# A change to a kernel

A Trainium2 kernel in raw Bass. Each change is traced through the code before it is run; then its result is given, and at the end why.

## The inputs

The reference program's inputs, by name, type and shape:

~~~text
x: float32 [16, 64, 128, 128]
L0_conv_spec_w1_r: float32 [64, 64, 16, 16]
L0_conv_spec_w1_i: float32 [64, 64, 16, 16]
L0_conv_spec_w2_r: float32 [64, 64, 16, 16]
L0_conv_spec_w2_i: float32 [64, 64, 16, 16]
L0_conv_conv_w: float32 [64, 64]
L0_conv_conv_b: float32 [64]
L0_conv_k1_base: float32 [64, 64]
L0_conv_k1_spline: float32 [64, 64, 8]
L0_conv_k1_scaler: float32 [64, 64]
L0_conv_k2_base: float32 [64, 64]
L0_conv_k2_spline: float32 [64, 64, 8]
L0_conv_k2_scaler: float32 [64, 64]
~~~

## The kernel

This version passes the check below. Parts that the changes do not touch are left out, as marked.

~~~python
from contextlib import ExitStack
import numpy as np
import concourse.bass as bass
from concourse import mybir
F32 = mybir.dt.float32
ALU = mybir.AluOpType
ACT = mybir.ActivationFunctionType
AX = mybir.AxisListType
P = 128
B, C, H, W = 16, 64, 128, 128
G = 32
CG = C // G
MODES = 16
# ... lines 14 to 23 stand in the diff
N_GRP = C // CH_GRP
MIX_ROWS = 8
MIX_BUFS = 3
MIX_CHUNKS = 2 * MODES // MIX_ROWS
S_BANK = 8
PAIRS = B // 2
TN = 1024
TH = TN // W
TILES_PAIR = H * W // TN
TILES = PAIRS * TILES_PAIR
MM = 512
RING = 4
# ... lines 36 to 54 left out
        ("dft_h", dft_h), ("dft_w", dft_w), ("inv_h", inv_h), ("inv_w", inv_w),
        ("pick", pick), ("ident", np.eye(C)))}
def build(nc, x, w1_r, w1_i, w2_r, w2_i, conv_w, conv_b, k1_base, k1_spline, k1_scaler,
          k2_base, k2_spline, k2_scaler, dft_h, dft_w, inv_h, inv_w, pick, ident, out):
    modes_dram = nc.dram_tensor("modes_scratch", [2 * MODES, 2 * B, MODES * C], F32, kind="Internal").ap()
    rows_dram = nc.dram_tensor("rows_scratch", [B, H, 2 * MODES * C], F32, kind="Internal").ap()
# ... lines 61 to 72 stand in the diff
        x_loaded = keep.enter_context(nc.semaphore("x_loaded"))
        rows_loaded = keep.enter_context(nc.semaphore("rows_loaded"))
        inverse_rows(nc, locals())
        second_half(nc, locals())
def first_half(nc, t):
    with ExitStack() as ctx:
        def sb(name, shape):
            return ctx.enter_context(nc.sbuf_tensor(name, shape, F32))
# ... lines 81 to 85 left out
        with ExitStack() as inner:
            t["rs_signed"] = inner.enter_context(nc.sbuf_tensor("rs_signed", [P, 2, B], F32))
            t["mix_w"] = [inner.enter_context(nc.sbuf_tensor(f"mix_w{i}", [P, C, MIX_ROWS, MODES], F32))
                          for i in range(MIX_BUFS)]
            t["modes_doubled"] = [inner.enter_context(nc.semaphore(f"modes_doubled{i}")) for i in range(2)]
            t["mix_loaded"] = [inner.enter_context(nc.semaphore(f"mix_loaded{k}")) for k in range(MIX_CHUNKS)]
            statistics(nc, t)
            mix_modes(nc, t)
def load_mix_part(nc, t, k, part, o0, n_o):
    half, rows = k // (MODES // MIX_ROWS), k % (MODES // MIX_ROWS) * MIX_ROWS
    src = ((t["w1_r"], t["w1_i"]), (t["w2_r"], t["w2_i"]))[half][part]
    nc.sync.dma_start(t["mix_w"][k % MIX_BUFS][part * C:(part + 1) * C, bass.ds(o0, n_o)],
                      src[:, bass.ds(o0, n_o), rows:rows + MIX_ROWS, :]).then_inc(t["mix_loaded"][k], 16)
def place(j):
    if isinstance(j, int):
        return j // TILES_PAIR, j % TILES_PAIR, j % RING, j % 2
    return (j >> 4) & (PAIRS - 1), j & (TILES_PAIR - 1), j & (RING - 1), j & 1
# ... lines 103 to 105 left out
def load_tile(sp, t, where):
    pair, k, slot, par = where
    sp.dma_start(t["x_ring"][:, bass.ds(slot, 1), :].rearrange("p a n -> p (a n)"),
                 tile_in_dram(t["x"], pair, k)).then_inc(t["x_loaded"], 16)
    for i in range(2):
        src = t["rows_dram"].rearrange("(p i) (t h) (q o) -> p i t q h o", i=2, h=TH, o=C)
        src = src[bass.ds(pair, 1), i, bass.ds(k, 1), :, :, :].rearrange("p t q h o -> (p t q) h o")
        dst = t["rows_t"][i * 2 * MODES:(i + 1) * 2 * MODES, bass.ds(par, 1), :, i * C:(i + 1) * C]
        sp.dma_start(dst.rearrange("q a h o -> q (a h) o"), src).then_inc(t["rows_loaded"], 16)
def prepare_weights(nc, t):
    conv_blk, conv_bias, kan_w, inv_w_sb = t["conv_blk"], t["conv_bias"], t["kan_w"], t["inv_w_sb"]
    with ExitStack() as ctx:
        def sb(name, shape):
# ... lines 119 to 134 stand in the diff
        def _(sp):
# ... lines 136 to 143 stand in the diff
            for d in range(2):
                sp.dma_start(conv_bias[d * C:(d + 1) * C, :],
# ... lines 146 to 186 stand in the diff
                    pe.wait_ge(turn_kept, n - 1)
                nc.tensor.matmul(turned[n % 2][:], src.rearrange("o d i -> o (d i)"), eye[:],
                                 start=True, stop=True).then_inc(turn_done, 1)
def forward(nc, t):
    modes, stats = t["modes"], t["stats"]
    with ExitStack() as ctx:
        def sb(name, shape):
            return ctx.enter_context(nc.sbuf_tensor(name, shape, F32))
        def sem(name):
            return ctx.enter_context(nc.semaphore(name))
# ... lines 197 to 202 left out
        along_h = [ctx.enter_context(nc.psum_tensor(f"along_h{i}", [P, CH_GRP, NU], F32)) for i in range(4)]
        along_w = [ctx.enter_context(nc.psum_tensor(f"along_w{i}", [C, S_BANK, 2, 2 * MODES], F32)) for i in range(3)]
# ... lines 205 to 212 left out
        def _(sp):
            def load(par, b):
                for q in range(PARTS):
                    src = t["x"][b].rearrange("c h w -> h c w") if isinstance(b, int) else \
                        t["x"][bass.ds(b, 1)].rearrange("a c h w -> h (a c) w")
                    sp.dma_start(img[:, par, q * QC:(q + 1) * QC, :],
                                 src[:, q * QC:(q + 1) * QC, :]).then_inc(img_loaded[par][q], 16)
# ... lines 220 to 228 left out
        def _(dve):
            with dve.Fori(0, B // 2) as b2:
                for par in range(2):
                    b = 2 * b2 + par
                    for q in range(PARTS):
                        dve.wait_ge(img_loaded[par][q], 16 * (b2 + 1))
                        for g in range(q * QC // CG, (q + 1) * QC // CG):
                            ins = nc.vector.bn_stats(stats[:, bass.ds(b, 1), g, :],
                                                     img[:, par, CG * g:CG * (g + 1), :].rearrange("p c w -> p (c w)"))
                    dve.wait_ge(along_w_done, b + 1)
                    for i in range(3):
                        n = min(S_BANK, NS - S_BANK * i)
                        ins = nc.vector.tensor_copy(
                            modes[0:C, S_BANK * i:S_BANK * i + n, :, :, bass.ds(b, 1)].rearrange("p s g m b -> p (s g m) b"),
                            along_w[i][:, 0:n, :, :].rearrange("p s g (m b) -> p (s g m) b", b=1))
                    ins.then_inc(modes_kept, 1)
        @block.tensor
        def _(pe):
            pe.sem_inc(modes_kept, 1)
            pe.wait_ge(tables_loaded, 32)
            with pe.Fori(0, B // 2) as b2:
                for par in range(2):
                    b = 2 * b2 + par
                    for g in range(N_GRP):
# ... lines 253 to 255 left out
                        for c in range(CH_GRP):
                            ins = nc.tensor.matmul(along_h[g % 4][:, c, :], img[:, par, CH_GRP * g + c, :],
                                                   dft_h_sb[:], start=True, stop=True)
                        ins.then_inc(along_h_done, 1)
                    pe.wait_ge(freq_ready, N_GRP * b + (N_GRP + 4))
                    pe.wait_ge(modes_kept, b + 1)
                    for s in range(NS):
                        dst = along_w[s // S_BANK][:, s % S_BANK, :, :].rearrange("p g m -> p (g m)")
                        ins = nc.tensor.matmul(dst, freq[:, par, s, :], dft_w_sb[:, 0, :],
                                               start=True, stop=(s == 0))
                        if s > 0:
                            ins = nc.tensor.matmul(dst, freq[:, par, MODES + s, :], dft_w_sb[:, 1, :],
# ... lines 268 to 280 left out
def statistics(nc, t):
    modes, stats = t["modes"], t["stats"]
    conv_blk, conv_bias, pair_rs, pair_consts = t["conv_blk"], t["conv_bias"], t["pair_rs"], t["pair_consts"]
    with ExitStack() as ctx:
        def sb(name, shape):
            return ctx.enter_context(nc.sbuf_tensor(name, shape, F32))
        def sem(name):
            return ctx.enter_context(nc.semaphore(name))
# ... lines 289 to 299 left out
        doubled = sb("doubled", [P, B])
# ... lines 301 to 304 left out
        ps_mean = ctx.enter_context(nc.psum_tensor("ps_mean", [P, B, G], F32))
        ps_var = ctx.enter_context(nc.psum_tensor("ps_var", [P, B, G], F32))
# ... lines 307 to 313 left out
        def _(sp):
            sp.dma_start(pick_sb[:], t["pick"]).then_inc(pick_loaded, 16)
            for k, ss in enumerate((slice(0, S_BANK), slice(S_BANK, NS))):
                for part in range(2):
                    src = modes[0:C, ss, :, part * MODES:(part + 1) * MODES, :]
                    dst = modes[C:P, ss, :, (1 - part) * MODES:(2 - part) * MODES, :]
                    sp.dma_start(dst.rearrange("p s g k b -> p (s g) (k b)"),
                                 src.rearrange("p s g k b -> p (s g) (k b)")).then_inc(t["modes_doubled"][k], 16)
# ... lines 322 to 324 left out
        def _(pe):
            pe.wait_ge(set_up, 2)
            for eo in range(2):
                ins = nc.tensor.matmul(ps_mean[:], avg[:], stats[:, :, :, 3 * eo + 1], start=(eo == 0), stop=(eo == 1))
            ins.then_inc(mean_done, 1)
# ... lines 330 to 332 left out
            for eo in range(2):
                ins = nc.tensor.matmul(ps_var[:], avg_sq[:], dev_sq[:, eo], start=False, stop=(eo == 1))
            ins.then_inc(var_done, 1)
            pe.wait_ge(rm_ready, 1)
            nc.tensor.matmul(ps_bias[:], conv_blk[:], pair_rm[:], start=True, stop=True).then_inc(bias_done, 1)
# ... lines 338 to 342 left out
        def _(dve):
            links = [0]
            def link(ins):
                links[0] += 1
                ins.then_inc(chain, 1)
                dve.wait_ge(chain, links[0])
# ... lines 349 to 355 left out
            nc.vector.scalar_tensor_tensor(out=dev_sq[:], in0=dev[:], scalar=float(n_half), in1=dev[:],
                                           op0=ALU.mult, op1=ALU.mult).then_inc(dev_ready, 1)
            def pick_own(k, src, dst):
                link(nc.vector.tensor_tensor(picked[:, k], src[:], pick_sb[:].unsqueeze(1).to_broadcast([P, B, G]),
                                             ALU.mult))
                link(nc.vector.tensor_reduce(dst[:], picked[:, k], AX.X, ALU.add))
# ... lines 362 to 365 left out
            link(nc.vector.tensor_scalar(var[:], var[:], EPS, None, ALU.add))
            dve.sem_inc(var_ready, 1)
            dve.wait_ge(root_ready, 1)
            link(nc.vector.reciprocal(quot[:], root[:]))
            link(nc.vector.tensor_tensor(quot[:], quot[:], var[:], ALU.mult))
            link(nc.vector.tensor_tensor(doubled[:], quot[:], root[:], ALU.add))
            link(nc.vector.tensor_scalar(doubled[:], doubled[:], 0.5, None, ALU.mult))
            link(nc.vector.reciprocal(rs_c[:], doubled[:]))
            for half in range(2):
                rows = slice(half * C, (half + 1) * C)
                link(nc.vector.tensor_copy(pair_rs[rows, :], rs_c[rows, half:B:2]))
                link(nc.vector.tensor_copy(pair_mean[rows, :], mean_c[rows, half:B:2]))
            nc.vector.tensor_tensor(pair_rm[:], pair_rs[:], pair_mean[:], ALU.mult).then_inc(rm_ready, 1)
# ... lines 379 to 385 stand in the diff
            dve.wait_ge(t["modes_doubled"][0], 32)
            for half in range(2):
                rows = slice(half * C, (half + 1) * C)
                dc = modes[rows, 0, 0, half * MODES, :]
                link(nc.vector.scalar_tensor_tensor(out=dc, in0=mean_c[rows, :], scalar=-float(H * W), in1=dc,
                                                    op0=ALU.mult, op1=ALU.add))
def mix_modes(nc, t):
    modes, modes_dram, rs_signed = t["modes"], t["modes_dram"], t["rs_signed"]
    with ExitStack() as ctx:
        def sb(name, shape):
            return ctx.enter_context(nc.sbuf_tensor(name, shape, F32))
        def sem(name):
            return ctx.enter_context(nc.semaphore(name))
        normed = [sb(f"normed{i}", [P, MODES + 1, 2, B]) for i in range(2)]
        mixed = [sb(f"mixed{i}", [2 * B, MODES * C]) for i in range(2)]
        ps = [ctx.enter_context(nc.psum_tensor(f"mix_ps{i}", [C, 2, MM], F32)) for i in range(2)]
        cleared = sem("mix_cleared")
# ... lines 403 to 407 left out
        def _(dve):
            nc.vector.memset(normed[0][:, MODES, :, :], 0.0).then_inc(cleared, 1)
            nc.vector.memset(normed[1][:, MODES, :, :], 0.0).then_inc(cleared, 1)
            for quarter in range(4):
                half, x0 = quarter // 2, quarter % 2 * S_BANK
                if quarter == 1:
                    dve.wait_ge(t["modes_doubled"][1], 32)
                with dve.Fori(0, S_BANK // 2) as x2:
                    for u in range(2):
                        xx = 2 * x2 + (u + x0)
                        s = xx if half == 0 else xx * -1 + MODES
                        dve.wait_ge(mix_done, xx + (MODES * half + 1))
                        nc.vector.tensor_tensor(
# ... lines 421 to 423 left out
                            ALU.mult).then_inc(normed_ready, 1)
        @block.tensor
        def _(pe):
            pe.sem_inc(mix_done, 2)
            pe.wait_ge(cleared, 2)
            for k in range(MIX_CHUNKS):
                pe.wait_ge(t["mix_loaded"][k], 32 if k < 2 else 16 * MIX_ROWS)
                with pe.Fori(0, CHUNK) as x2:
                    for u in range(2):
# ... lines 433 to 435 left out
                        for ky in range(MODES):
                            ins = nc.tensor.matmul(
# ... lines 438 to 441 left out
                        ins.then_inc(mix_done, 1)
        @block.scalar
        def _(act):
            act.sem_inc(mix_kept, 2)
            act.sem_inc(stored[0], 16)
            act.sem_inc(stored[1], 16)
# ... lines 448 to 454 left out
        def _(sp):
            for k in range(MIX_CHUNKS):
                if MIX_BUFS <= k + 2 < MIX_CHUNKS:
                    sp.wait_ge(mix_done, MIX_ROWS * k + 2)
                with sp.Fori(0, CHUNK) as x2:
                    for u in range(2):
                        n = 2 * x2 + (u + MIX_ROWS * k)
                        sp.wait_ge(mix_kept, n + 3)
                        sp.dma_start(modes_dram[bass.ds(n, 1)].rearrange("a q f -> (a q) f"),
                                     mixed[u][:]).then_inc(stored[u], 16)
# ... lines 465 to 468 left out
def inverse_rows(nc, t):
    modes_dram, rows_dram = t["modes_dram"], t["rows_dram"]
    with ExitStack() as ctx:
        def sb(name, shape):
            return ctx.enter_context(nc.sbuf_tensor(name, shape, F32))
        def sem(name):
            return ctx.enter_context(nc.semaphore(name))
        K = 4 * MODES
        BANKS = 2 * MODES * C // MM
# ... lines 478 to 487 left out
        src = modes_dram.rearrange("k (q b) f -> (k q) b f", b=B)
        block = ctx.enter_context(nc.Block())
        @block.sync
        def _(sp):
# ... lines 492 to 522 left out
            for p in range(2):
                for u in range(2):
                    sp.wait_ge(rows_stored[p][u], 16 * (PAIRS // 2 + 1))
        @block.tensor
        def _(pe):
            pe.wait_ge(inv_h_loaded, 32)
            pe.wait_ge(inv_h_zero, 2)
            with pe.Fori(0, PAIRS // 2) as pair2:
                for p in range(2):
                    pair = 2 * pair2 + p
                    pe.wait_ge(spec_loaded[p], 32 * (pair2 + 1))
                    for k in range(BANKS):
                        for u in range(2):
                            pe.wait_ge(rows_kept[u], BANKS * pair + (k + 1))
                            part, cols = k // (BANKS // 2), k % (BANKS // 2) * MM
                            nc.tensor.matmul(ps[u][k][:], inv_h_sb[u][:, part, :], spec[p][:, cols:cols + MM],
                                             start=True, stop=True).then_inc(rows_done[u], 1)
        def keep(eng, u, copy):
            eng.sem_inc(rows_kept[u], BANKS)
            for p in range(2):
                eng.sem_inc(rows_stored[p][u], 16)
            with eng.Fori(0, PAIRS // 2) as pair2:
                for p in range(2):
                    eng.wait_ge(rows_stored[p][u], 16 * (pair2 + 1))
                    for k in range(BANKS):
                        eng.wait_ge(rows_done[u], 2 * BANKS * pair2 + (BANKS * p + k + 1))
                        copy(rows[p][u][:, k * MM:(k + 1) * MM], ps[u][k][:]).then_inc(rows_kept[u], 1)
        @block.scalar
        def _(act):
            keep(act, 0, lambda dst, src_: nc.scalar.activation(dst, src_, ACT.Copy))
        @block.vector
        def _(dve):
            for u in range(2):
                other = slice((1 - u) * K, (2 - u) * K)
                nc.vector.memset(inv_h_sb[u][other], 0.0).then_inc(inv_h_zero, 1)
# ... lines 558 to 565 stand in the diff
            return ctx.enter_context(nc.sbuf_tensor(name, shape, F32))
        def ps(name):
# ... lines 568 to 603 stand in the diff
        assert (LOOP1 - LOOP0) % 2 == 0
        def steps(eng, body):
            for i in range(first, LOOP0):
                body(i, i)
            with eng.Fori(0, (LOOP1 - LOOP0) // 2) as turn:
                for u in range(2):
# ... lines 610 to 632 stand in the diff
        block = ctx.enter_context(nc.Block())
        @block.sync
        def _(sp):
            def store(where):
                sp.dma_start(tile_in_dram(out, *where[:2]), act_out[:]).then_inc(out_stored, 16)
            for j in range(2, RING):
                sp.wait_ge(y_done, j)
                load_tile(sp, t, place(j))
            with sp.Fori(1, TILES - RING + 1) as i:
                stored, loaded = place(i - 1), place(i + (RING - 1))
                sp.wait_ge(x_added, 16 * i)
                store(stored)
                load_tile(sp, t, loaded)
            for j in range(TILES - RING, TILES):
                sp.wait_ge(x_added, 16 * (j + 1))
                store(place(j))
# ... lines 649 to 659 stand in the diff
                pair = j // TILES_PAIR if isinstance(j, int) else (j >> 4) & (PAIRS - 1)
                if like >= 2:
                    dve.wait_ge(y_done, j - 1)
                    dve.wait_ge(S_ready[0], j - 1)
# ... lines 664 to 776 stand in the diff
                pe.wait_ge(x_loaded, 16 * (j + 1))
                pe.wait_ge(rows_loaded, 32 * (j + 1))
                pe.wait_ge(conv_ready, j + 1)
                if not isinstance(j, int) or j > 0:
                    pe.wait_ge(S_ready[0], j)
                src = tile_of(x_ring, j)
                for n in range(TN // MM):
                    nc.tensor.matmul(y_ps[:, n * MM:(n + 1) * MM], conv_t[par][:], src[:, n * MM:(n + 1) * MM],
                                     start=True, stop=False, skip_group_check=True)
                    for h in range(n * MM // W, (n + 1) * MM // W):
                        ins = nc.tensor.matmul(y_ps[:, h * W:(h + 1) * W], rows[:, par, h, :], inv_w_sb[:],
# ... lines 788 to 819 stand in the diff
def kernel(**inputs):
    import numpy as _np
    import concourse.bacc as _bacc
    from concourse import mybir as _mybir
    from concourse.bass_utils import run_bass_kernel_spmd as _run
    nc = _bacc.Bacc("TRN2", target_bir_lowering=False, num_devices=1)
# ... lines 826 to 830 left out
    for name, a in tables().items():
# ... lines 832 to 837 left out
~~~

## The check

Each version is built for the chip and then run in the instruction-level simulator with its race detector on. The run must end, and the outputs must be finite and agree with the reference within bounds. A version can fail by a data race, a semaphore race, a deadlock, NaN or inf, wrong values, a read of memory that it has not written, or a refusal by the build. The simulator fills memory that was never written with NaN and refuses most reads of bytes that still belong to an earlier tile. The race detector takes semaphore waits and drains, with what follows from them, as order. Queue order serves between TensorE's matmuls and transposes, except in the row-tile case below; on another engine it does not order a compute instruction's write after an earlier compute instruction's read, whatever the distance. It also counts as data races, when nothing orders them, two engines on one PSUM bank and 32-partition quadrant, reads included; two matmuls from different row tiles of one tiling mode into one bank and quadrant; and two Pool instructions in which different Q7 cores both read or both write the same 16 partitions, the cores being counted from each operand's start partition. A wait on an engine's compute instruction covers its earlier compute instructions. Most reads of SBUF or PSUM bytes last written under another tensor's name are refused, padding included.

## Change 1, to the kernel above

~~~diff
--- before.py
+++ after.py
@@ -14,10 +14,12 @@
 EPS = 1e-5
 ORDER, GRID = 3, 5
 KNOT = 2.0 / GRID
-XSCALE = 1.0 / KNOT
-XSHIFT = (1.0 + ORDER * KNOT) / KNOT
 NB = GRID + ORDER
-NF = 1 + NB
+EDGE = (NB + ORDER) * KNOT / 2
+KNOTS = [(k + 0.5) * KNOT for k in range(NB // 2 + 1)]
+NK = len(KNOTS)
+F_SILU, F_X, F_ABS, F_CUBES, F_SQUARE, F_CUBE = 0, 1, 2, 3, 3 + 2 * NK, 4 + 2 * NK
+NF = 5 + 2 * NK
 NS = MODES + 1
 NU = 2 * MODES + 1
 CH_GRP = 8
@@ -61,12 +63,13 @@
     with ExitStack() as keep:
         def held(name, shape):
             return keep.enter_context(nc.sbuf_tensor(name, shape, F32))
-        kan_w = [held(f"kan_w{l}", [P, NF, P]) for l in range(2)]
+        kan_b = [held(f"kan_b{l}", [P, 1]) for l in range(2)]
+        kan_w = [held(f"kan_w{l}", [P, NF, C]) for l in range(2)]
         conv_blk = held("conv_blk", [P, P])
         conv_bias = held("conv_bias", [P, 1])
         inv_w_sb = held("inv_w_sb", [P // 2, W])
         pair_rs = held("pair_rs", [P, PAIRS])
-        pair_consts = held("pair_consts", [P, PAIRS, 3])
+        pair_consts = held("pair_consts", [P, PAIRS, 2])
         first_half(nc, locals())
         x_ring = held("x_ring", [P, RING, TN])
         rows_t = held("rows_t", [P // 2, 2, TH, P])
@@ -119,16 +122,21 @@
             return ctx.enter_context(nc.sbuf_tensor(name, shape, F32))
         def sem(name):
             return ctx.enter_context(nc.semaphore(name))
+        PAD = ORDER + 1
         spline = [sb(f"spline{l}", [C, C, NB]) for l in range(2)]
         scaler = [sb(f"scaler{l}", [C, C]) for l in range(2)]
+        padded = [sb(f"padded{l}", [C, C, NB + 2 * PAD]) for l in range(2)]
+        diff = [[sb(f"diff{l}{k}", [C, C, NB + 2 * PAD - 1 - k]) for k in range(PAD)] for l in range(2)]
+        inner = [sb(f"inner{l}", [C, 4, C]) for l in range(2)]
+        both = [sb(f"both{l}", [C, NK, C]) for l in range(2)]
+        sums = [sb(f"sums{l}", [C, 3, C]) for l in range(2)]
         mats = [sb(f"mats{l}", [C, NF, 2, C]) for l in range(2)]
         conv_nat = sb("conv_nat", [C, 2, C])
         eye = sb("eye", [C, C])
         turned = [ctx.enter_context(nc.psum_tensor(f"turned{i}", [P, C], F32)) for i in range(2)]
         natural_loaded, consts_loaded = sem("natural_loaded"), sem("consts_loaded")
-        scaled, sixth, mixed, cleared = sem("scaled"), sem("sixth"), sem("mixed"), sem("cleared")
+        worked, doubled, bias_ready = sem("worked"), sem("doubled"), sem("bias_ready")
         turn_done, turn_kept = sem("turn_done"), sem("turn_kept")
-        n_natural = 0
         jobs = [(l, f) for l in range(2) for f in range(NF)] + [(None, 0)]
         block = ctx.enter_context(nc.Block())
         @block.sync
@@ -136,8 +144,7 @@
             loads = [(eye[:], t["ident"])]
             for l, (b_, s_, c_) in enumerate(((t["k1_base"], t["k1_spline"], t["k1_scaler"]),
                                               (t["k2_base"], t["k2_spline"], t["k2_scaler"]))):
-                loads += [(spline[l][:], s_), (scaler[l][:], c_)]
-                loads += [(mats[l][:, 0, d, :], b_) for d in range(2)]
+                loads += [(spline[l][:], s_), (scaler[l][:], c_), (mats[l][:, F_SILU, 0, :], b_)]
             loads += [(conv_nat[:, d, :], t["conv_w"]) for d in range(2)]
             for dst, src in loads:
                 sp.dma_start(dst, src).then_inc(natural_loaded, 16)
@@ -146,41 +153,82 @@
                              t["conv_b"].rearrange("(c a) -> c a", a=1)).then_inc(consts_loaded, 16)
             sp.dma_start(inv_w_sb[:], t["inv_w"]).then_inc(consts_loaded, 16)
             sp.wait_ge(natural_loaded, 16 * len(loads))
-            sp.wait_ge(consts_loaded, 48)
-        n_loads = 1 + 2 * 4 + 2
+            for l in range(2):
+                sp.wait_ge(bias_ready, l + 1)
+                sp.dma_start(t["kan_b"][l][C:P, :], t["kan_b"][l][0:C, :]).then_inc(consts_loaded, 16)
+            sp.wait_ge(consts_loaded, 80)
+        n_loads = 1 + 2 * 3 + 2
         @block.vector
         def _(dve):
-            nc.vector.memset(conv_blk[:], 0.0).then_inc(cleared, 1)
+            links = [0]
+            def link(ins):
+                links[0] += 1
+                ins.then_inc(worked, 1)
+                dve.wait_ge(worked, links[0])
+            nc.vector.memset(conv_blk[:], 0.0)
+            for l in range(2):
+                link(nc.vector.memset(padded[l][:], 0.0))
             dve.wait_ge(natural_loaded, 16 * n_loads)
             for l in range(2):
-                nc.vector.scalar_tensor_tensor(
-                    out=spline[l][:], in0=spline[l][:], scalar=1.0 / 6.0,
-                    in1=scaler[l][:].unsqueeze(2).to_broadcast([C, C, NB]),
-                    op0=ALU.mult, op1=ALU.mult).then_inc(scaled, 1)
-            for l in range(2):
-                dve.wait_ge(scaled, l + 1)
-                w = [spline[l][:, :, k] for k in range(NB)]
-                for rho in range(2):
-                    f = 1 + 4 * rho
-                    for d in range(2):
-                        m = mats[l][:, :, d, :]
-                        nc.vector.tensor_tensor(m[:, f, :], w[rho + 4], w[rho], ALU.subtract).then_inc(mixed, 1)
-                        nc.vector.tensor_scalar(m[:, f + 1, :], w[rho + 4], -1.0, None, ALU.mult).then_inc(mixed, 1)
-                        nc.vector.tensor_copy(m[:, f + 2, :], w[rho + 2]).then_inc(mixed, 1)
-                        nc.vector.tensor_tensor(m[:, f + 3, :], w[rho + 6], w[rho + 2], ALU.subtract).then_inc(mixed, 1)
-            dve.wait_ge(cleared, 1)
+                link(nc.vector.tensor_tensor(padded[l][:, :, PAD:PAD + NB], spline[l][:],
+                                             scaler[l][:].unsqueeze(2).to_broadcast([C, C, NB]), ALU.mult))
+                for k in range(PAD):
+                    src, n = (diff[l][k - 1] if k else padded[l]), NB + 2 * PAD - 1 - k
+                    link(nc.vector.tensor_tensor(diff[l][k][:], src[:, :, 1:n + 1], src[:, :, 0:n], ALU.subtract))
+                jump = diff[l][PAD - 1]
+                unit = 1.0 / (6.0 * KNOT ** 3)
+                w = [padded[l][:, :, PAD + k] for k in range(NB)]
+                mid = NB // 2
+                far, near, far_d, near_d = (inner[l][:, k, :] for k in range(4))
+                nc.vector.tensor_tensor(far, w[mid - 2], w[mid + 1], ALU.add)
+                nc.vector.tensor_tensor(near, w[mid - 1], w[mid], ALU.add)
+                nc.vector.tensor_tensor(far_d, w[mid + 1], w[mid - 2], ALU.subtract)
+                link(nc.vector.tensor_tensor(near_d, w[mid], w[mid - 1], ALU.subtract))
+                m = mats[l][:, :, 0, :]
+                for q in range(NK):
+                    right, left = jump[:, :, mid + 2 + q], jump[:, :, mid + 1 - q]
+                    nc.vector.tensor_scalar(m[:, F_CUBES + 2 * q, :], right, unit, None, ALU.mult)
+                    nc.vector.tensor_scalar(m[:, F_CUBES + 2 * q + 1, :], left, -unit, None, ALU.mult)
+                    ins = nc.vector.tensor_tensor(both[l][:, q, :], right, left, ALU.add)
+                link(ins)
+                zero, second, first = (sums[l][:, k, :] for k in range(3))
+                nc.vector.scalar_tensor_tensor(out=zero, in0=near, scalar=23.0, in1=far, op0=ALU.mult, op1=ALU.add)
+                nc.vector.tensor_tensor(second, far, near, ALU.subtract)
+                nc.vector.scalar_tensor_tensor(out=m[:, F_X, :], in0=near_d, scalar=5.0, in1=far_d,
+                                               op0=ALU.mult, op1=ALU.add)
+                nc.vector.scalar_tensor_tensor(out=m[:, F_CUBE, :], in0=near_d, scalar=-3.0, in1=far_d,
+                                               op0=ALU.mult, op1=ALU.add)
+                link(nc.vector.tensor_scalar(first, both[l][:, 0, :], 2.0 * KNOTS[0] ** 2 * unit, None, ALU.mult))
+                nc.vector.tensor_scalar(zero, zero, 1.0 / 48.0, None, ALU.mult)
+                nc.vector.tensor_scalar(m[:, F_X, :], m[:, F_X, :], 1.0 / (8.0 * KNOT), None, ALU.mult)
+                nc.vector.tensor_scalar(m[:, F_CUBE, :], m[:, F_CUBE, :], unit, None, ALU.mult)
+                link(nc.vector.tensor_scalar(second, second, 1.0 / (4.0 * KNOT ** 2), None, ALU.mult))
+                for q, a in enumerate(KNOTS):
+                    d = both[l][:, q, :]
+                    nc.vector.scalar_tensor_tensor(out=zero, in0=d, scalar=-unit * a ** 3, in1=zero,
+                                                   op0=ALU.mult, op1=ALU.add)
+                    ins = nc.vector.scalar_tensor_tensor(out=second, in0=d, scalar=-unit * a, in1=second,
+                                                         op0=ALU.mult, op1=ALU.add)
+                    if q:
+                        ins = nc.vector.scalar_tensor_tensor(out=first, in0=d, scalar=2.0 * unit * a * a, in1=first,
+                                                             op0=ALU.mult, op1=ALU.add)
+                    link(ins)
+                nc.vector.tensor_copy(m[:, F_SQUARE, :], second)
+                nc.vector.tensor_copy(m[:, F_ABS, :], first)
+                nc.vector.tensor_reduce(t["kan_b"][l][0:C, :], zero, AX.X, ALU.add).then_inc(bias_ready, 1)
+                link(nc.vector.memset(both[l][:], 0.0))
+                nc.vector.tensor_copy(mats[l][:, :, 1, :], mats[l][:, :, 0, :]).then_inc(doubled, 1)
             for n, (l, f) in enumerate(jobs):
                 dve.wait_ge(turn_done, n + 1)
                 if l is None:
                     nc.vector.tensor_copy(conv_blk[0:C, 0:C], turned[n % 2][0:C, :])
                     nc.vector.tensor_copy(conv_blk[C:P, C:P], turned[n % 2][C:P, :]).then_inc(turn_kept, 1)
                 else:
-                    nc.vector.tensor_copy(kan_w[l][:, f, 0:C], turned[n % 2][:])
-                    nc.vector.tensor_copy(kan_w[l][:, f, C:P], turned[n % 2][:]).then_inc(turn_kept, 1)
+                    nc.vector.tensor_copy(kan_w[l][:, f, :], turned[n % 2][:]).then_inc(turn_kept, 1)
         @block.tensor
         def _(pe):
             pe.wait_ge(natural_loaded, 16 * n_loads)
-            pe.wait_ge(mixed, 2 * 2 * 2 * 4)
+            pe.wait_ge(doubled, 2)
             for n, (l, f) in enumerate(jobs):
                 src = conv_nat[:] if l is None else mats[l][:, f, :, :]
                 if n >= 2:
@@ -379,7 +427,6 @@
             dve.wait_ge(bias_done, 1)
             link(nc.vector.tensor_copy(pair_consts[:, :, 0], pair_rs[:]))
             link(nc.vector.tensor_scalar(pair_consts[:, :, 1], ps_bias[:], -1.0, conv_bias[:, 0:1], ALU.mult, ALU.add))
-            link(nc.vector.tensor_scalar(pair_consts[:, :, 2], pair_consts[:, :, 1], XSCALE, XSHIFT, ALU.mult, ALU.add))
             for part in range(2):
                 link(nc.vector.tensor_copy(t["rs_signed"][:, part, :], rs_c[:]))
             link(nc.vector.tensor_scalar(t["rs_signed"][C:P, 0, :], rs_c[C:P, :], -1.0, None, ALU.mult))
@@ -558,8 +605,8 @@
             nc.vector.memset(t["rows_t"][:], 0.0).then_inc(tiles_zero, 1)
             keep(dve, 1, nc.vector.tensor_copy)
 def second_half(nc, t):
-    out, kan_w, conv_blk, inv_w_sb, pair_consts = (
-        t[n] for n in ("out", "kan_w", "conv_blk", "inv_w_sb", "pair_consts"))
+    out, kan_w, kan_b, conv_blk, inv_w_sb, pair_consts = (
+        t[n] for n in ("out", "kan_w", "kan_b", "conv_blk", "inv_w_sb", "pair_consts"))
     x_ring, rows, x_loaded, rows_loaded = (t[n] for n in ("x_ring", "rows_t", "x_loaded", "rows_loaded"))
     with ExitStack() as ctx:
         def sb(name, shape):
@@ -568,36 +615,34 @@
             return ctx.enter_context(nc.psum_tensor(name, [P, TN], F32))
         def sem(name):
             return ctx.enter_context(nc.semaphore(name))
-        consts = [sb(f"consts{p}", [P, 3]) for p in range(2)]
+        consts = [sb(f"consts{p}", [P, 2]) for p in range(2)]
         conv_t = [sb(f"conv_t{p}", [P, P]) for p in range(2)]
-        X = [[sb(f"X{l}{p}", [P, TN]) for p in range(2)] for l in range(2)]
-        S = [[sb(f"S{l}{p}", [P, TN]) for p in range(2)] for l in range(2)]
-        fold = [sb(f"fold{p}", [P, TN]) for p in range(2)]
-        e_ = [sb(f"e{p}", [P, TN]) for p in range(2)]
-        g_ = [sb(f"g{p}", [P, TN]) for p in range(2)]
-        q_ = [sb(f"q{p}", [P, TN]) for p in range(2)]
-        F1, F2, Cn, Cp = ([sb(f"{name}{p}", [P, TN]) for p in range(2)] for name in ("F1_", "F2_", "Cn", "Cp"))
-        phi = [[sb(f"phi{p}{m}", [P, TN]) for m in range(4)] for p in range(2)]
+        X = [sb(f"X{l}", [P, TN]) for l in range(2)]
+        S = [sb(f"S{l}", [P, TN]) for l in range(2)]
+        clipped = [sb(f"clipped{l}", [P, TN]) for l in range(2)]
+        size = [sb(f"size{l}", [P, TN]) for l in range(2)]
+        square = [sb(f"square{l}", [P, TN]) for l in range(2)]
+        offset = [[sb(f"offset{l}{q}", [P, TN]) for q in range(NK)] for l in range(2)]
+        cube = [[sb(f"cube{q}{side}", [P, TN]) for side in "rl"] for q in range(NK)]
+        inner_cube = sb("inner_cube", [P, TN])
         act_out = sb("act_out", [P, TN])
-        const = {v: sb(f"const{v}".replace("-", "m"), [P, 1]) for v in (-1, -2, -4, -7, 10)}
-        xshift = sb("xshift", [P, 1])
+        knot = [sb(f"knot{q}", [P, 1]) for q in range(NK)]
         y_ps, l2_ps = ps("y_ps"), ps("l2_ps")
         l1_ps = [ps("l1_ps0"), ps("l1_ps1")]
         out_stored = sem("out_stored")
-        consts_ready, conv_ready = sem("consts_ready"), sem("conv_ready")
+        consts_ready, conv_ready, knots_ready = sem("consts_ready"), sem("conv_ready"), sem("knots_ready")
         y_done = sem("y_done")
         X_ready = [sem("X0_ready"), sem("X1_ready")]
         S_ready = [sem("S0_ready"), sem("S1_ready")]
-        shifts_ready = sem("shifts_ready")
+        clip_ready = [sem("clip0_ready"), sem("clip1_ready")]
+        size_ready = [sem("size0_ready"), sem("size1_ready")]
+        offset_ready = [sem("offset0_ready"), sem("offset1_ready")]
+        square_ready = [sem("square0_ready"), sem("square1_ready")]
+        cube_ready = [sem("cube0_ready"), sem("cube1_ready")]
+        used = [sem("used0"), sem("used1")]
+        USES = NK + 1
         gelu_ready = sem("gelu_ready")
         x_added = sem("x_added")
-        clip_ready = sem("clip_ready")
-        clip0_ready = sem("clip0_ready")
-        fold_ready = sem("fold_ready")
-        zigzag_ready = sem("zigzag_ready")
-        F_ready, C_ready = sem("F_ready"), sem("C_ready")
-        phi_ready = sem("phi_ready")
-        phi_used = sem("phi_used")
         seen = sem("seen")
         first, last = -1, TILES - 1
         LOOP0, LOOP1 = 2, TILES - 4
@@ -610,23 +655,18 @@
                     body(2 * turn + (LOOP0 + u), LOOP0 + u)
             for i in range(LOOP1, last + 1):
                 body(i, i)
-        def l1_over(j):
-            return 2 if isinstance(j, int) and j == 0 else 4 * j
-        def l2_over(j):
-            return 4 * TILES if isinstance(j, int) and j == last else 4 * j + 6
-        def has_l1(like):
-            return like + 1 <= last
-        def has_l2(like):
-            return like >= 0
-        def halves(i, like):
-            found = []
-            m = 2 * i + 1 if like >= 0 else 0
-            if has_l1(like):
-                found += [(m, 0, i + 1, (like + 1) % 2, rho) for rho in range(2)]
-                m = m + 1
-            if has_l2(like):
-                found += [(m, 1, i, like % 2, rho) for rho in range(2)]
-            return found
+        def work(i, like):
+            return [(0, i + 1, like + 1)] * (like < last) + [(1, i, like)] * (like >= 0)
+        def following(i, like, layer):
+            if layer == 0 and like >= 0:
+                return 1, i, like, False
+            if layer == 0:
+                return 0, i + 2, like + 2, True
+            if like + 2 <= last:
+                return 0, i + 2, like + 2, False
+            if like + 1 <= last:
+                return 1, i + 1, like + 1, True
+            return None
         def tile_of(ring, j):
             slot = j % RING if isinstance(j, int) else j & (RING - 1)
             return ring[:, slot, :] if isinstance(slot, int) else ring[:, bass.ds(slot, 1), :].rearrange("p a n -> p (a n)")
@@ -649,11 +689,9 @@
             sp.wait_ge(out_stored, 16 * TILES)
         @block.gpsimd
         def _(pool):
-            def add_residual(j):
+            with pool.Fori(0, TILES) as j:
                 pool.wait_ge(gelu_ready, j + 1)
                 pool.dma_start(act_out[:], tile_of(x_ring, j), accum_op=ALU.add).then_inc(x_added, 16)
-            with pool.Fori(0, TILES) as j:
-                add_residual(j)
         @block.vector
         def _(dve):
             def prepare(j, par, like):
@@ -664,113 +702,98 @@
                 own = pair_consts[:, bass.ds(pair, 1), :].rearrange("p a k -> p (a k)")
                 nc.vector.tensor_copy(consts[par][:], own).then_inc(consts_ready, 1)
                 nc.vector.tensor_scalar(conv_t[par][:], conv_blk[:], own[:, 0:1], None, ALU.mult).then_inc(conv_ready, 1)
-            def clip(half):
-                m, layer, tile, par, rho = half
-                if rho == 0:
-                    return
+            def clip(layer, tile, like):
                 dve.wait_ge(X_ready[layer], tile + 1)
-                nc.vector.tensor_scalar(fold[rho][:], X[layer][par][:], float(rho), float(rho + 10),
-                                        ALU.max, ALU.min).then_inc(clip_ready, 1)
-            def polynomials(half):
-                turn, layer, tile, par, rho = half
-                dve.wait_ge(zigzag_ready, 6 * turn + (3 * rho + 3))
-                nc.vector.scalar_tensor_tensor(out=F1[rho][:], in0=q_[rho][:], scalar=3.0, in1=e_[rho][:],
-                                               op0=ALU.subtract, op1=ALU.mult).then_inc(F_ready, 1)
-                nc.vector.scalar_tensor_tensor(out=F2[rho][:], in0=g_[rho][:], scalar=3.0, in1=q_[rho][:],
-                                               op0=ALU.subtract, op1=ALU.mult).then_inc(F_ready, 1)
-            def bases(half):
-                turn, layer, tile, par, rho = half
-                dve.wait_ge(F_ready, 4 * turn + (2 * rho + 2))
-                nc.vector.scalar_tensor_tensor(out=Cn[rho][:], in0=F1[rho][:], scalar=1.0, in1=F2[rho][:],
-                                               op0=ALU.subtract, op1=ALU.add).then_inc(C_ready, 1)
-                nc.vector.scalar_tensor_tensor(out=Cp[rho][:], in0=F1[rho][:], scalar=1.0, in1=F2[rho][:],
-                                               op0=ALU.add, op1=ALU.subtract).then_inc(C_ready, 1)
-            def cut(half, like, m):
-                turn, layer, tile, par, rho = half
-                if like >= 0 and m == 0:
-                    dve.wait_ge(phi_used, 2 * turn + (rho - 1))
-                dve.wait_ge(C_ready, 4 * turn + (2 * rho + 1 + m // 2))
-                knot, op, src = ((4, ALU.is_lt, Cn), (8, ALU.is_lt, Cn), (2, ALU.is_ge, Cp), (6, ALU.is_ge, Cp))[m]
-                nc.vector.scalar_tensor_tensor(out=phi[rho][m][:], in0=X[layer][par][:], scalar=float(rho + knot),
-                                               in1=src[rho][:], op0=op, op1=ALU.mult).then_inc(phi_ready, 1)
+                if like >= 1:
+                    dve.wait_ge(used[layer], USES * tile - (USES - 1))
+                    dve.wait_ge(cube_ready[layer], (2 * NK + 1) * tile)
+                nc.vector.tensor_scalar(clipped[layer][:], X[layer][:], -EDGE, EDGE,
+                                        ALU.max, ALU.min).then_inc(clip_ready[layer], 1)
+            def cubes(layer, tile, like, q):
+                dve.wait_ge(offset_ready[layer], NK * tile + (q + 1))
+                before = (1, tile - 2, like - 2) if layer == 0 else (0, tile + 1, like + 1)
+                if like == 1 and layer == 0:
+                    before = (0, tile - 1, like - 1)
+                if like == last and layer == 1:
+                    before = (1, tile - 1, like - 1)
+                if before[2] >= 0:
+                    dve.wait_ge(used[before[0]], USES * before[1] + (q + 1))
+                for side, (a, op) in enumerate(((KNOTS[q], ALU.max), (-KNOTS[q], ALU.min))):
+                    nc.vector.scalar_tensor_tensor(out=cube[q][side][:], in0=clipped[layer][:], scalar=a,
+                                                   in1=offset[layer][q][:], op0=op,
+                                                   op1=ALU.mult).then_inc(cube_ready[layer], 1)
+                return before
+            def cube_of_x(layer, tile, like, before):
+                dve.wait_ge(square_ready[layer], tile + 1)
+                if before[2] >= 0:
+                    dve.wait_ge(used[before[0]], USES * before[1] + USES)
+                nc.vector.tensor_tensor(inner_cube[:], clipped[layer][:], square[layer][:],
+                                        ALU.mult).then_inc(cube_ready[layer], 1)
             def step(i, like):
-                later = halves(i, like) + (halves(i + 1, like + 1) if like < last else [])
-                for k, half in enumerate(halves(i, like)):
-                    if k + 2 < len(later):
-                        clip(later[k + 2])
-                    bases(half)
-                    for m in range(3):
-                        cut(half, like, m)
-                    if k + 1 < len(later):
-                        polynomials(later[k + 1])
-                    cut(half, like, 3)
-                    if k == 1 and like + 3 <= last:
-                        prepare(i + 3, (like + 3) % 2, like + 3)
+                for layer, tile, like_ in work(i, like):
+                    after = following(i, like, layer)
+                    for q in range(NK):
+                        before = cubes(layer, tile, like_, q)
+                        if q == 1 and after and not after[3]:
+                            clip(*after[:3])
+                        if q == 2 and layer == 0 and like + 3 <= last:
+                            prepare(i + 3, (like + 3) % 2, like + 3)
+                    cube_of_x(layer, tile, like_, before)
+                    if after and after[3]:
+                        clip(*after[:3])
             for j in range(2):
                 prepare(j, j, j)
-            for v, tile in const.items():
-                nc.vector.memset(tile[:], float(v)).then_inc(shifts_ready, 1)
-            nc.vector.memset(xshift[:], XSHIFT).then_inc(shifts_ready, 1)
-            for half in halves(first, first):
-                clip(half)
-            polynomials(halves(first, first)[0])
+            for q in range(NK):
+                nc.vector.memset(knot[q][:], -KNOTS[q]).then_inc(knots_ready, 1)
+            clip(0, 0, 0)
             steps(dve, step)
         @block.scalar
         def _(act):
-            def evacuate_y(j, par, like):
-                act.wait_ge(y_done, j + 1)
-                act.wait_ge(consts_ready, j + 1)
-                if like >= 0:
-                    act.wait_ge(phi_used, l1_over(j - 2))
-                nc.scalar.activation(X[0][par][:], y_ps[:], ACT.Relu, bias=consts[par][:, 2:3],
-                                     scale=XSCALE).then_inc(X_ready[0], 1)
-                nc.scalar.activation(S[0][par][:], y_ps[:], ACT.Silu, bias=consts[par][:, 1:2]).then_inc(S_ready[0], 1)
-            def evacuate_l1(j, par):
-                act.wait_ge(phi_used, l1_over(j))
-                nc.scalar.activation(X[1][par][:], l1_ps[par][:], ACT.Relu, bias=xshift[:, 0:1],
-                                     scale=XSCALE).then_inc(X_ready[1], 1)
-                nc.scalar.activation(S[1][par][:], l1_ps[par][:], ACT.Silu).then_inc(S_ready[1], 1)
+            def take(layer, tile, par, like):
+                if layer == 0:
+                    act.wait_ge(y_done, tile + 1)
+                    act.wait_ge(consts_ready, tile + 1)
+                    src, bias = y_ps, consts[par][:, 1:2]
+                else:
+                    act.wait_ge(used[0], USES * tile + USES)
+                    src, bias = l1_ps[par], kan_b[0][:, 0:1]
+                if like >= 1:
+                    act.wait_ge(clip_ready[layer], tile)
+                nc.scalar.activation(X[layer][:], src[:], ACT.Identity, bias=bias).then_inc(X_ready[layer], 1)
+                if like >= 1:
+                    act.wait_ge(used[layer], USES * tile - (USES - 1))
+                nc.scalar.activation(S[layer][:], src[:], ACT.Silu, bias=bias).then_inc(S_ready[layer], 1)
+            def squares(layer, tile, like):
+                act.wait_ge(clip_ready[layer], tile + 1)
+                nc.scalar.activation(size[layer][:], clipped[layer][:], ACT.Abs).then_inc(size_ready[layer], 1)
+                act.wait_ge(size_ready[layer], tile + 1)
+                for q in range(NK):
+                    nc.scalar.activation(offset[layer][q][:], size[layer][:], ACT.Square,
+                                         bias=knot[q][:, 0:1]).then_inc(offset_ready[layer], 1)
+                if like >= 1:
+                    act.wait_ge(used[layer], USES * tile)
+                nc.scalar.activation(square[layer][:], size[layer][:], ACT.Square).then_inc(square_ready[layer], 1)
             def gelu(j, like):
-                act.wait_ge(phi_used, l2_over(j))
+                act.wait_ge(used[1], USES * j + USES)
                 if like >= 1:
                     act.wait_ge(out_stored, 16 * j)
-                nc.scalar.activation(act_out[:], l2_ps[:], ACT.Gelu).then_inc(gelu_ready, 1)
-            def zigzag(half):
-                m, layer, tile, par, rho = half
-                f = fold[rho][:]
-                if rho == 0:
-                    act.wait_ge(X_ready[layer], tile + 1)
-                    nc.scalar.activation(f, X[layer][par][:], ACT.Relu, bias=const[10][:], scale=-1.0)\
-                        .then_inc(clip0_ready, 1)
-                    act.wait_ge(clip0_ready, m + 1)
-                else:
-                    act.wait_ge(clip_ready, m + 1)
-                for k, centre in enumerate((7 if rho else 4, 4, 2)):
-                    nc.scalar.activation(f, f, ACT.Abs, bias=const[-centre][:]).then_inc(fold_ready, 1)
-                    act.wait_ge(fold_ready, 6 * m + (3 * rho + k + 1))
-                if not isinstance(m, int) or m >= 1:
-                    act.wait_ge(F_ready, 4 * m + (2 * rho - 2))
-                nc.scalar.activation(e_[rho][:], f, ACT.Identity, bias=const[-1][:]).then_inc(zigzag_ready, 1)
-                nc.scalar.activation(q_[rho][:], f, ACT.Square, bias=const[-1][:]).then_inc(zigzag_ready, 1)
-                nc.scalar.activation(g_[rho][:], f, ACT.Abs, bias=const[-2][:], scale=2.0).then_inc(zigzag_ready, 1)
+                nc.scalar.activation(act_out[:], l2_ps[:], ACT.Gelu, bias=kan_b[1][:, 0:1]).then_inc(gelu_ready, 1)
             def step(i, like):
-                now = halves(i, like)
-                after = (now + (halves(i + 1, like + 1) if like < last else []))[1:]
-                for k in range(len(now)):
-                    if k < len(after):
-                        zigzag(after[k])
-                    if k == 1 and like >= 0 and like + 2 <= last:
-                        evacuate_y(i + 2, like % 2, like)
-                    if k == 1 and like >= 1:
+                for layer, tile, like_ in work(i, like):
+                    after = following(i, like, layer)
+                    if after:
+                        take(after[0], after[1], after[2] % 2, after[2])
+                    if layer == 0 and like >= 1:
                         gelu(i - 1, like - 1)
-                    if k == min(2, len(now) - 1) and has_l1(like):
-                        evacuate_l1(i + 1, (like + 1) % 2)
-            act.wait_ge(shifts_ready, 6)
-            evacuate_y(0, 0, -1)
-            zigzag(halves(first, first)[0])
-            evacuate_y(1, 1, -1)
+                    if after:
+                        squares(*after[:3])
+                if like == last:
+                    gelu(last - 1, last - 1)
+                    gelu(last, last)
+            act.wait_ge(knots_ready, NK)
+            take(0, 0, 0, 0)
+            squares(0, 0, 0)
             steps(act, step)
-            gelu(last, last)
         @block.tensor
         def _(pe):
             def y(j, par, like):
@@ -788,32 +811,38 @@
                                                start=False, stop=((h + 1) % (MM // W) == 0), skip_group_check=True)
                 ins.then_inc(y_done, 1)
             def product(dst, layer, f, src):
+                pe.sem_inc(seen, 1)
                 for n in range(TN // MM):
                     for r in range(2):
                         rows_, cols = slice(r * C, (r + 1) * C), slice(n * C, (n + 1) * C)
-                        ins = nc.tensor.matmul(dst[cols, r * MM:(r + 1) * MM], kan_w[layer][rows_, f, cols],
+                        ins = nc.tensor.matmul(dst[cols, r * MM:(r + 1) * MM], kan_w[layer][rows_, f, :],
                                                src[rows_, n * MM:(n + 1) * MM], start=(f == 0), stop=(f == NF - 1),
                                                tile_position=(r * C, n * C))
                 return ins
             def step(i, like):
-                if like >= 0 and like + 2 <= last:
+                if like + 2 <= last:
                     y(i + 2, like % 2, like)
-                for turn, layer, tile, par, rho in halves(i, like):
-                    n = 2 * turn + rho
-                    dst = l1_ps[par] if layer == 0 else l2_ps
-                    if rho == 0:
-                        pe.wait_ge(S_ready[layer], tile + 1)
-                        if layer == 1 and like >= 1:
-                            pe.wait_ge(gelu_ready, i)
-                        pe.sem_inc(seen, 1)
-                        product(dst, layer, 0, S[layer][par])
-                    for m in range(4):
-                        pe.wait_ge(phi_ready, 4 * n + m + 1)
-                        pe.sem_inc(seen, 1)
-                        ins = product(dst, layer, 1 + 4 * rho + m, phi[rho][m])
-                    ins.then_inc(phi_used, 1)
+                for layer, tile, like_ in work(i, like):
+                    dst = l1_ps[like_ % 2] if layer == 0 else l2_ps
+                    pe.wait_ge(S_ready[layer], tile + 1)
+                    if layer == 0 and like_ >= 2:
+                        pe.wait_ge(S_ready[1], tile - 1)
+                    if layer == 1 and like_ >= 1:
+                        pe.wait_ge(gelu_ready, tile)
+                    product(dst, layer, F_SILU, S[layer])
+                    pe.wait_ge(size_ready[layer], tile + 1)
+                    product(dst, layer, F_X, clipped[layer])
+                    product(dst, layer, F_ABS, size[layer])
+                    for q in range(NK):
+                        for side in range(2):
+                            pe.wait_ge(cube_ready[layer], (2 * NK + 1) * tile + (2 * q + side + 1))
+                            ins = product(dst, layer, F_CUBES + 2 * q + side, cube[q][side])
+                        ins.then_inc(used[layer], 1)
+                    pe.wait_ge(square_ready[layer], tile + 1)
+                    product(dst, layer, F_SQUARE, square[layer])
+                    pe.wait_ge(cube_ready[layer], (2 * NK + 1) * tile + (2 * NK + 1))
+                    product(dst, layer, F_CUBE, inner_cube).then_inc(used[layer], 1)
             y(0, 0, -2)
-            y(1, 1, -2)
             steps(pe, step)
 _INS = ["x", "spec_w1_r", "spec_w1_i", "spec_w2_r", "spec_w2_i", "conv_w", "conv_b", "k1_base", "k1_spline",
         "k1_scaler", "k2_base", "k2_spline", "k2_scaler"]
~~~

### Trace

1. The diff in order.
 - Constants: XSCALE and XSHIFT go; EDGE=2.2, KNOTS=0.2,0.6,1.0,1.4,1.8, NK=5, NF=15.
 - Held: `kan_b` [P,1] x2 added, `kan_w` [P,15,64], `pair_consts` last dimension 2.
 - `prepare_weights`: new scratch, semaphores `worked`, `doubled`, `bias_ready`; one base load per layer; DMA of `kan_b` to the upper half.
 - `statistics`: the third constant is dropped.
 - `second_half`: X, S, clipped, size, square, offset per layer; cube and `inner_cube` shared by layers; `used` with USES=6; DVE, ACT and PE steps rewritten; Pool's helper inlined.

2. Mathematics. With h=0.4 the knots are t_k=-2.2+0.4k. `padded` has 16 entries; the differences have 15, 14, 13, 12, and jump[n]=w[n]-4w[n-1]+6w[n-2]-..., the truncated-cubic coefficient at t_n. Right knots use index 6+q (t_6=0.2), left 5-q (t_5=-0.2). max(x,a)(|x|-a)² = (x-a)₊³ + a(|x|-a)². The min form is the negated mirror, and its weight is -unit. The surplus a(x²-2a|x|+a²) is cancelled by `-unit * a ** 3`, `-unit * a` and `2.0 * unit * a * a`. Middle piece: (23 near+far)/48, (5 near_d+far_d)/(8h), (far-near)/(4h²), (far_d-3 near_d)/(6h³) match the uniform B-spline. Beyond ±2.2 the spline is zero and clipping gives that end value. Rounding: features up to about 11 times unit 2.6 cancel in fp32, which leaves errors far below usual bounds.

3. Are the DVE chains in `prepare_weights` ordered? The Trainium skill's VectorE page warns that a same-engine read-after-write needs a semaphore. `far..near_d` end in a link before their readers; `both` ends in `link(ins)`; zero, second, first, F_X and F_CUBE are linked before the in-place scalings, which are linked before the loop, which links every q. The copies to F_SQUARE and F_ABS are covered by `link(nc.vector.memset(both[l][:], 0.0))`, since a wait covers earlier instructions. That memset overwrites `both` only after its last linked reader. Then `mats[...,1,:]` copies complete data, F_SILU included, because `natural_loaded` reached 16*9; the list holds 1+6+2=9 loads.

4. Bias: the reduce writes partitions 0 to 63 and increments `bias_ready`; SP waits l+1 and copies to 64 to 127. `consts_loaded`: 3+2 DMAs = 80. PE waits `doubled` 2, and 31 jobs alternate `turned`, with the old waits. Each `kan_w` row is fully written by a [128,64] copy. The `conv_blk` memset precedes the linked padded memsets.

5. Space. The weight scratch is 2*30976+768, about 63 KB; with modes 69632, stats 12288 and about 9 KB held, it is near 154 KB. The second half has 32 tiles of 4 KiB = 128 KiB, plus x_ring 16 KiB, rows_t 8 KiB and about 10 KB, well below 208 KiB. PSUM has four 4 KiB tensors = 16 KiB.

6. Item order: (0,0),(0,1),(1,0),(0,2),(1,1),...,(0,127),(1,126),(1,127). `following` gives i=-1: (0,1) late; (0,i+1)->(1,i); (1,i)->(0,i+2); (1,126)->(1,127) late; (1,127)->None. It agrees with `work`. Loop values like=2,3 share parity with i=2*turn+2+u.

7. Does a shared cube get overwritten while PE reads it? `before` names the preceding item: (0,2)->(1,0), (1,1)->(0,2), special cases (0,1)->(0,0) and (1,127)->(1,126). The wait is 6*tile+q+1, while PE increments once after both sides of q, then once after F_CUBE: 6 per tile. `inner_cube` waits for the sixth.

8. `clipped`: clip waits `used` 6*tile-5, which is after PE's F_X and first cube pair of tile-1, and `cube_ready` 11*tile, all DVE reads. ACT's Abs read is covered because PE waited `size_ready`. DVE's own reads of the new data follow `offset_ready`, which descends from `clip_ready`.

9. ACT rewriting its own operands: Abs writes `size` while earlier Squares might still read it? `clip_ready` tile+1 follows `cube_ready` 11*tile, whose last increment followed `square_ready` tile. The last ACT read is therefore complete. PE's F_ABS read precedes the `used` value that clip required. offset is released by the same cube count; square waits `used` 6*tile for PE and clip covers DVE. X waits `clip_ready` tile; S waits `used` 6*tile-5, after F_SILU.

10. PSUM. y(j) waits `S_ready[0]` j, after both ACT reads of y_ps. l1_ps parity waits `S_ready[1]` tile-1; l2_ps waits `gelu_ready` tile. In `product`, row tile r writes only free half r, bank r of the tensor, and n picks the partition half, so different row tiles never share a bank and quadrant, as the PSUM page of the Trainium skill demands. Start is F_SILU=0, stop is F_CUBE=14, issued last. The layout swap of layer 0 is undone by layer 1, and the channel bias is equal in both halves.

11. First trips for deadlock. PE: y(0), y(1) (needs `S_ready[0]` 1), then (0,0). ACT: take(0,0), squares(0,0), take(0,1) with clip 1 and used 1, then squares(0,1) needs clip 2 and used 6. DVE finishes (0,0)'s 11 outputs before the late clip, so PE can finish. At (0,1), q=1, clip(1,0) needs X from take(1,0), which needs used[0] 6: met. In a middle step, gelu(i-1) needs (1,i-1), finished a step earlier, and it precedes squares(1,i); PE's (1,i) waits for it without a cycle.

12. End: ACT takes (1,127) after (0,127) completes at used[0]=768; squares waits clip_ready[1] 128 and used[1] 762; gelu(126) follows, freeing PE's wait `gelu_ready` 127; gelu(127) waits 768 and stores 0 to 126. Gelus count 0..125 plus two.

13. Do SP reloads of rows_t race y? Load i+3 follows x_added 16*i, hence gelu(i-1). ACT issued before it take(0,i+1), which waited `y_done` i+2, so y(i+1), the previous reader of that parity, is complete. x_ring slot i-1 is free by the accumulate. `prepare(i+3)` waits y_done i+2 and S_ready[0] i+2, both reachable, and both free its par buffers.

14. Forecast: no fault found. The riskiest access is the `size`/`offset` overwrite on ACT in tile+1, closed by `dve.wait_ge(cube_ready[layer], (2 * NK + 1) * tile)` inside clip. What remains is the check's unseen tolerance for the cancelling cubics and the builder's handling of the loop expressions.

Verdict before the run: it passes the check (chance of passing: 86 in 100).

### Result

The version failed with a semaphore race.

~~~text
SemaphoreRace: SP (I-3188) increments semaphore 150:x_loaded from 64 to 80 and is not ordered after PE (I-4486)'s wait for it >= 64, which can be met by SP (I-3136) (incremented it to 64) and also by this update: on hardware the wait may pass after either.
~~~

## Trying a fix

The message says that SP's fifth x load, tile 4, raises `x_loaded` from 64 to 80 and is ordered neither after PE's wait for 64, in `y(3)`, nor after tile 3's load, which reached 64. SP issues tile 4 at i = 1 after `sp.wait_ge(x_added, 16 * i)`, so only after `gelu(0)`. The new ACT step issues that Gelu after `used[1]` reaches 6, when item (1,0) ends. PE issues `y(3)` only afterwards, at the start of step 1, so only `y(2)` is covered. The rewritten Gelu and PE steps set this off; step 13 followed the buffers alone. `rows_loaded` has the same gap. The repair can order load i + 3 after `y(i+2)`, as the prologue's `y_done` wait does. A wait between store and load cures both semaphores and leaves the store free.

~~~diff
--- before.py
+++ after.py
@@ -683,4 +683,5 @@
                 sp.wait_ge(x_added, 16 * i)
                 store(stored)
+                sp.wait_ge(y_done, i + (RING - 1))
                 load_tile(sp, t, loaded)
             for j in range(TILES - RING, TILES):
~~~

A `y_done` count of i + 3 means that `y(i+2)` has passed its waits on `x_loaded` and `rows_loaded`, so the next loads follow both. The largest count is 127 of 128. `y(i+2)` needs only earlier loads, and store i - 1 goes out first, so no cycle is seen: the next Gelu to need a store comes after that `y`. The remaining risk is a second race or a value error that this report hid. Chance of passing: 88 in 100.

The patched version passed the check.

The run confirms that the `y_done` wait cures the race on both load counts, simulated only, not on a chip. Load i+3 can no longer overlap `y(i+2)`. Having SP wait for tile i+2's loads would also serve. "The rewritten Gelu and PE steps set this off" is half right: `y(i + 2, like % 2, like)` still opens PE's step, and only the ACT order took the cover away.

## Why change 1 failed

The message and the wait rule decide: an increment beyond a waited count must follow that wait or the increments it counted. The Trainium skill's DMA page gives the chip's reason: with two DMAs in flight on one semaphore, early engine completions of the later can fill the count, so y could read stale bytes. Before the change, `evacuate_y(i + 2, like % 2, like)` stood ahead of `gelu(i - 1, like - 1)` on ACT and proved y(i+2).

The trace in hindsight. Step 13 asked whether "SP reloads of rows_t race y", found that "y(i+1), the previous reader of that parity, is complete", and closed. That fact is correct and settles the bytes being overwritten. It left the shared counts `x_loaded` and `rows_loaded` unchecked.

The load of tile i+3 raises `x_loaded` to 16*(i+4), so y(i+2)'s wait for 16*(i+3) has to have passed, unless the loads it counts are known to be complete. The step's own chain ended one tile short of that. Putting i=1 in would show the gap, and so would comparing the ACT order before and after.

Step 14 then declared no fault and named the `size`/`offset` overwrite as the riskiest access. The patched version keeps that access as it was and passes.

To carry over. When a change reorders the engine work behind a DMA's release, check for each shared DMA semaphore that the wait for count n has passed, or that the DMAs it counts are known to be complete, before the DMA that raises it beyond n is issued, separately from whether the destination buffer is free.
